# A change to a kernel

A Trainium2 kernel in raw Bass. Each change is traced through the code before it is run; then its result is given, and at the end why.

## The inputs

From the reference program:

~~~python
kernel_name = 'mk_lm_tower_d2_tok_ids768_r4_22989d'
~~~

The reference program's inputs, by name, type and shape:

~~~text
x: int32 [64, 128]
mask_BS_i1_0: int32 [64, 128]
L0_tok_tok_w: float32 [30522, 192]
L0_tok_pos_w: float32 [128, 192]
L0_tok_type_w: float32 [2, 192]
L0_tok_gamma: float32 [192]
L0_tok_beta: float32 [192]
L0_attn_Wq: float32 [192, 192]
L0_attn_bq: float32 [192]
L0_attn_Wk: float32 [192, 192]
L0_attn_bk: float32 [192]
L0_attn_Wv: float32 [192, 192]
L0_attn_bv: float32 [192]
L0_attn_Wout: float32 [192, 192]
L0_attn_bout: float32 [192]
L0_ffn_W1: float32 [8, 192, 768]
L0_ffn_b1: float32 [8, 768]
L0_ffn_W2: float32 [8, 768, 192]
L0_ffn_b2: float32 [8, 192]
L0_ffn_Wr: float32 [192, 8]
L0_ffn_br: float32 [8]
L1_attn_qkv_w: float32 [576, 192]
L1_attn_qkv_b: float32 [576]
L1_attn_out_w: float32 [192, 192]
L1_attn_out_b: float32 [192]
L1_attn_rel_pos_emb: float32 [33, 16]
L1_ffn_weights_in: float32 [21, 192]
L1_ffn_weights_out: float32 [21, 192]
~~~

## The kernel

This version passes the check below. Parts that the changes do not touch are left out, as marked.

~~~python
from contextlib import ExitStack
import numpy as np
# ... lines 3 to 8 stand in the diff
ACT = mybir.ActivationFunctionType
AX = mybir.AxisListType
T, B = 64, 128
D = 192
D1 = D - 128
NT = T * B // 128
H, DH = 12, 16
G, A = 4, 3
QS = 2
E, TOPK, I = 8, 2, 768
NI = I // 128
BLK = 256
NBLK = T * B * TOPK // BLK + E
REL = 33
MAXREL = 16
LPAD = B - 1 - MAXREL
ROWW = (2 * B - 1) * H
NODES = 21
LAST = NODES - 1
EPS = 1e-5
SCALE = DH ** -0.5
class Chain:
    def __init__(self, eng, sem):
        self.eng, self.sem, self.at, self.base, self.per = eng, sem, 0, 0, 0
    def loop(self, step, per):
        self.base, self.at = self.at + step * per, 0
    def step(self, ins):
        self.at += 1
        ins.then_inc(self.sem, 1)
    def done(self):
        self.eng.wait_ge(self.sem, self.base + self.at)
    def link(self, ins):
        self.step(ins)
        self.done()
def upto(t, tiles=NT):
    return max(0, min(t + 1, tiles)) if isinstance(t, int) else t + 1
def after(eng, sem, value):
    if not isinstance(value, int) or value > 0:
        eng.wait_ge(sem, value)
UNROLL = 4
class Step:
    def __init__(self, ages, n, half_n, p, tiles):
        self.ages, self.n, self.half_n, self.p, self.tiles = ages, n, half_n, p, tiles
    def has(self, k):
        return k in self.ages and (not isinstance(self.n, int) or 0 <= self.n - self.ages[k] < self.tiles)
    def tile(self, k):
        return self.n - self.ages[k]
    def pair(self, k):
        return self.half_n + (self.p % 2 - self.ages[k]) // 2
    def two(self, k):
        return (self.p - self.ages[k]) % 2
    def four(self, k):
        return (self.p - self.ages[k]) % 4
def pipeline(eng, ages, body, links=None, per=0, tiles=NT):
    head = UNROLL * (2 if max(ages.values()) < 8 else 3)
    for n in range(head):
        body(Step(ages, n, n // 2, n % UNROLL, tiles))
    at0 = links.at if links else 0
    with eng.Fori(0, (tiles - head) // UNROLL) as i:
        if links:
            links.base, links.at = at0 + i * (per * UNROLL), 0
        for p in range(UNROLL):
            body(Step(ages, UNROLL * i + (head + p), 2 * i + (head + p) // 2, p, tiles))
    if links:
        assert links.at == per * UNROLL, (links.at, per)
        links.base, links.at = 0, at0 + per * (tiles - head)
    for n in range(tiles, tiles + max(ages.values())):
        body(Step(ages, n, n // 2, n % UNROLL, tiles))
AGES = [dict(gather=0, emb=1, ln=2, xn=3, qk=4, v=5, s=5, pt=6, o=7, y=8, z=9, lg=10),
        dict(gather=0, emb=1, xn=2, qk=3, v=4, r=3, s=5, pt=6, o=7, y=8, z=9, lg=10)]
# ... lines 79 to 85 stand in the diff
    route_d = nc.dram_tensor("route_d", [2 * TOPK, T * B], F32).ap()
    rel_d = [nc.dram_tensor(f"rel_d{p}", [B, ROWW], F32).ap() for p in range(2)]
    with ExitStack() as ctx:
        def sb(name, shape, dt=F32):
            return ctx.enter_context(nc.sbuf_tensor(name, shape, dt))
        def two(name, shape, dt=F32):
            return [sb(f"{name}{p}", shape, dt) for p in range(2)]
        def sem(name):
            return ctx.enter_context(nc.semaphore(name))
        ps_s = ctx.enter_context(nc.psum_tensor("ps_s", [128, G, 512], F32))
        ps_t = ctx.enter_context(nc.psum_tensor("ps_t", [128, 512], F32))
        ps_q = ctx.enter_context(nc.psum_tensor("ps_q", [128, 512], F32))
        ps_k = ctx.enter_context(nc.psum_tensor("ps_k", [128, 512], F32))
        ps_v = ctx.enter_context(nc.psum_tensor("ps_v", [128, 512], F32))
        ps_pt = [ps_q, ps_k]
        ident = sb("ident", [128, 128])
        tri = sb("tri", [128, 128])
        ones = sb("ones", [128, 128])
        mhalf = sb("mhalf", [128, NT])
        epsc = sb("epsc", [128, 1])
        zrow = sb("zrow", [128, LPAD * H])
# ... lines 107 to 133 left out
        def four(name, shape, dt=F32):
# ... lines 135 to 149 left out
        zT1 = two("zT1", [D1 + 1, 128])
        mv = two("mv", [128, 2])
        mvb = two("mvb", [128, 2])
        veps = two("veps", [128, 1])
        rs = two("rs", [128, 1])
        rs2 = two("rs2", [128, 1])
        xn = two("xn", [128, D])
        xT0 = two("xT0", [128, 192])
        xT1 = two("xT1", [D1 + 1, 192])
        qT = four("qT", [128, QS, 128])
        kT = four("kT", [128, A, 128])
        vv = four("vv", [128, 2 * (H // 2) * 2 * (DH + 1)])
        score = two("score", [128, G, A, 128])
        mx = two("mx", [128, H])
        prob = two("prob", [128, H * 128])
        probT = two("probT", [128, H * 128])
        rden = two("rden", [128, H])
# ... lines 167 to 185 stand in the diff
                for j in range(6)]
        small = sb("small", [128, 12, NT])
        etab = sb("etab", [128, NBLK])
        etabi = sb("etabi", [128, NBLK], I32)
# ... lines 190 to 199 stand in the diff
            dma[name] = sem("ld_" + name)
            return dma[name]
        const_ld = dsem("const")
        N_CONST = 14
        ZROWS = 3
        ids_ld = dsem("ids")
        late_ld = dsem("late")
        pool_c = sem("pool_c")
        const_ok = sem("const_ok")
        zero_ok = sem("zero_ok")
        xs_zero = sem("xs_zero")
        rel_zero = sem("rel_zero")
        NAMES = ("idx_ok", "emb_rd", "mv_ok", "rs_ok", "mvb_ok", "rsb_ok", "pool", "dve", "xn_ok", "xT_ps",
                 "xT_sb", "q_ps", "q_sb", "k_ps", "k_sb", "r_ps", "r_sb", "pad_ok", "v_ps", "v_sb", "s_ps",
                 "s_rd", "s_sub", "p_sb", "pt_ps", "pt_sb", "o_ps", "o_sb", "oT_ps", "oT_sb", "y_ps", "y_ok",
                 "mvz_ok", "rsz_ok", "zn_ok", "zT_ps", "zT_sb", "lg_ps", "lg_sb")
        L = [{n: sem(f"L{l}_{n}") for n in NAMES} for l in range(2)]
        DMAS = ("tok", "pos", "h1", "rst", "rld")
        M = [{n: [sem(f"L{l}_{n}{p}") for p in range(2)] for n in DMAS} for l in range(2)]
        dve_c = sem("dve_c")
        spare = sem("spare")
# ... lines 221 to 224 left out
        def pool_steps(pool, l):
            S, M_, ages = L[l], M[l], AGES[l]
            src = [(idx, ids, tok, tok_w, M_["tok"])]
            if l == 1:
                src = [(idx, posi2[0], tok, ys_d, M_["tok"]), (idxb, posi2[1], posb, ys_d, M_["pos"])]
            def rsqrt(t, b, var_ok, var, out_ok, out, veps=veps):
                pool.wait_ge(S[var_ok], upto(t))
                pool.tensor_tensor(veps[b][:], var[b][:, 1:2], epsc[:], ALU.add).then_inc(S["pool"], 1)
                ch.at += 1
                pool.wait_ge(S["pool"], ch.base + ch.at)
                pool.tensor_tensor(out[b][:], veps[b][:], mhalf[:, 0:1], ALU.pow).then_inc(S[out_ok], 1)
            ch = Chain(pool, S["pool"])
            def body(st):
                if st.has("gather"):
                    t, b = st.tile("gather"), st.two("gather")
                    for ix, ids_, dst, table, ld in src:
                        after(pool, ld[b], 16 * st.pair("gather"))
                        pool.tensor_copy(ix[b][:], ids_[:, bass.ds(t, 1)]).then_inc(S["idx_ok"], 1)
                    pool.wait_ge(S["idx_ok"], len(src) * upto(t))
                    after(pool, S["emb_rd"], upto(t - 2))
                    settle(pool, spare)
                    for ix, ids_, dst, table, ld in src:
                        pool.indirect_dma_start(dst[b][:], None, table,
                                                bass.IndirectOffsetOnAxis(ap=ix[b][:], axis=0)).then_inc(ld[b], 16)
# ... lines 249 to 254 left out
                if st.has("r"):
                    t, b = st.tile("r"), st.two("r")
                    pool.wait_ge(S["r_sb"], upto(t))
# ... lines 258 to 268 left out
        def pe_steps(pe, l):
# ... lines 270 to 272 left out
            W = DH + 1
            def body(st):
# ... lines 275 to 278 left out
                def scores(j):
                    q4, a, g = st.four("s"), j // G, j % G
                    q = slice(32 * g, 32 * g + 32)
                    for c in range(128 // keys):
                        t = slice(keys * c, keys * c + keys)
                        last = pe.matmul(ps_s[t, g, a * keys:a * keys + keys], qT[q4][q, a // 2, t],
                                         kT[q4][q, a, t], start=True, stop=True)
                    if j == H - 1:
                        last.then_inc(S["s_ps"], 1)
                def queries_keys(j):
                    side, slot, chunk = int(j >= 2 * QS), j // 2, j % 2
                    b = st.two("qk")
                    if j == 0:
                        pe.wait_ge(S["xT_sb"], done("qk"))
# ... lines 293 to 297 left out
                    last = pe.matmul(bank[side][:, a * 128:a * 128 + 128], qk_w[l][chunk][:, o:o + 128],
                                     (xT0, xT1)[chunk][b][:, 0:128], start=(chunk == 0), stop=(chunk == 1))
                    if j in (2 * QS - 1, 2 * (QS + A) - 1):
                        last.then_inc(S["k_ps" if side else "q_ps"], 1)
                def out_project():
# ... lines 303 to 306 left out
                    pe_project(pe, ps_v[:, 0:D], oT0[b][:], oT1[b][:], o_w[l]).then_inc(S["y_ps"], 1)
                def values():
                    b = st.two("v")
                    pe.wait_ge(S["xT_sb"], done("v"))
# ... lines 311 to 313 left out
                    last = pe_project(pe, ps_v[:, 0:D], xT0[b][:, 0:128], xT1[b][:, 0:128], v_w[l])
                    if l == 0:
                        last = pe_project(pe, ps_v[:, D:2 * D], xT0[b][:, 64:192], xT1[b][:, 64:192], v_w[l])
                    last.then_inc(S["v_ps"], 1)
                def turn_probs(j, per):
                    b, t = st.two("pt"), st.tile("pt")
                    u = j // per
                    if j == 0:
                        pe.wait_ge(S["p_sb"], upto(t))
# ... lines 323 to 328 left out
                    last = pe.transpose(bank[u % 2][:, k * 128:k * 128 + 128], prob[b][:, j * 128:j * 128 + 128],
                                        ident[:])
                    if k == per - 1:
                        last.then_inc(S["pt_ps"], 1)
                def sums(j):
                    b, v = st.two("o"), st.four("o")
                    if l == 0:
                        r, c = j // 2, j % 2
                        o = (c * (H // 2) + r) * 2 * W
                        last = pe.matmul(ps_v[64 * c:64 * c + 64, r * 2 * W:(r + 1) * 2 * W],
                                         probT[b][:, r * 128 + 64 * c:r * 128 + 64 * c + 64],
                                         vv[v][:, o:o + 2 * W], start=True, stop=True)
                    else:
                        last = pe.matmul(ps_v[:, j * W:(j + 1) * W], probT[b][:, j * 128:j * 128 + 128],
                                         vv[v][:, j * W:(j + 1) * W], start=True, stop=True)
                    if j == H - 1:
                        last.then_inc(S["o_ps"], 1)
# ... lines 346 to 352 left out
                def turn_sums():
                    pe.wait_ge(S["o_sb"], done("y"))
                    pe_transpose(pe, ps_t, on[st.two("y")][:]).then_inc(S["oT_ps"], 1)
                def logits_of_outputs():
                    b, (w0, w1) = st.two("lg"), lg_w[l]
                    dst = ps_t[:, 256:256 + w0.shape[1]]
                    pe.wait_ge(S["zT_sb"], done("lg"))
                    pe.matmul(dst, zT0[b][:], w0[:], start=True, stop=False)
                    pe.matmul(dst, zT1[b][0:w1.shape[0], :], w1[:], start=False, stop=True).then_inc(S["lg_ps"], 1)
                def relative():
# ... lines 363 to 365 left out
                    for s, cols in enumerate((slice(0, 2 * G * REL), slice(2 * G * REL, 3 * G * REL))):
                        last = pe.matmul(ps_t[:, cols], qT[q4][:, s, :], relw[:, cols], start=True, stop=True)
                    last.then_inc(S["r_ps"], 1)
# ... lines 369 to 414 left out
                if st.has("xn"):
                    pe.wait_ge(S["xn_ok"], done("xn"))
                    pe_transpose(pe, ps_t[:, 0:256], xn[st.two("xn")][:]).then_inc(S["xT_ps"], 1)
                if st.has("z"):
                    pe.wait_ge(S["zn_ok"], done("z"))
                    pe_transpose(pe, ps_t[:, 256:512], zn[st.two("z")][:]).then_inc(S["zT_ps"], 1)
            pipeline(pe, ages, body)
        def act_steps(act, l):
# ... lines 423 to 425 left out
            def body(st):
# ... lines 427 to 434 left out
                def turned_sums():
                    if st.has("y"):
# ... lines 437 to 440 left out
                        act.activation(oT1[b][0:D1, :], ps_t[0:D1, 128:256], ACT.Copy).then_inc(S["oT_sb"], 1)
                    if st.has("lg"):
                        w = lg_w[l][0].shape[1]
                        act.wait_ge(S["lg_ps"], done("lg"))
                        act.activation(logits[:, bass.ds(st.tile("lg"), 1), 0:w],
                                       ps_t[:, 256:256 + w].rearrange("p (o e) -> p o e", o=1),
                                       ACT.Copy).then_inc(S["lg_sb"], 1)
                if st.has("pt"):
                    b = st.two("pt")
                    act.wait_ge(S["s_sub"], done("pt"))
                    act.activation(prob[b][:, 0:H * keys].rearrange("p (g a k) -> p g a k", g=G, a=A),
                                   score[b][:, :, :, 0:keys], ACT.Exp, scale=SCALE).then_inc(S["p_sb"], 1)
                if st.has("v"):
                    v = st.four("v")
                    act.wait_ge(S["v_ps"], done("v"))
                    if l == 0:
                        vb = vv[v][:].rearrange("p (c r s e) -> p c r s e", c=2, r=H // 2, s=2)
                        pv = ps_v[:, 0:2 * D].rearrange("p (w r s e) -> p w r s e", w=2, r=H // 2, s=2)
                        for c in range(2):
                            for s in range(2):
                                ins = act.activation(vb[64 * s:64 * s + 64, c, :, s, 0:DH],
                                                     pv[64 * s:64 * s + 64, 0 if s == c else 1, :, s, :], ACT.Copy)
                    else:
                        vj = vv[v][:, 0:H * (DH + 1)].rearrange("p (h e) -> p h e", h=H)
                        ins = act.activation(vj[:, :, 0:DH], ps_v[:, 0:D].rearrange("p (h e) -> p h e", h=H),
                                             ACT.Copy)
                    ins.then_inc(S["v_sb"], 1)
                turned_sums()
                if st.has("qk"):
                    q4 = st.four("qk")
                    act.wait_ge(S["q_ps"], done("qk"))
                    act.activation(qT[q4][:], bank[0][:, 0:QS * 128].rearrange("p (a t) -> p a t", a=QS),
                                   ACT.Copy).then_inc(S["q_sb"], 1)
                if st.has("qk"):
                    q4 = st.four("qk")
                    act.wait_ge(S["k_ps"], done("qk"))
                    src = bank[1][:, 0:A * 128].rearrange("p (a t) -> p a t", a=A)
                    if l == 0:
                        act.activation(kT[q4][:], src, ACT.Copy).then_inc(S["k_sb"], 1)
# ... lines 480 to 486 left out
                if st.has("r"):
# ... lines 488 to 490 left out
                    src = ps_t[:, 0:A * G * REL].rearrange("p (a g j) -> p a g j", a=A, g=G)
                    dst = rpad[b][:, LPAD:LPAD + REL, :].rearrange("p j (g a) -> p a g j", g=G)
                    for a in range(A):
                        ins = act.activation(dst[:, a], src[:, a], ACT.Copy)
                    ins.then_inc(S["r_sb"], 1)
                if st.has("pt") and npt == 3:
                    turned_probs(2)
                if st.has("xn"):
                    b = st.two("xn")
                    act.wait_ge(S["xT_ps"], done("xn"))
# ... lines 501 to 505 left out
                    act.activation(xT1[b][0:D1, 0:128], ps_t[0:D1, 128:256], ACT.Copy).then_inc(S["xT_sb"], 1)
                if st.has("z"):
# ... lines 508 to 510 left out
                    act.activation(zT1[b][0:D1, :], ps_t[0:D1, 384:512], ACT.Copy).then_inc(S["zT_sb"], 1)
            pipeline(act, ages, body)
        def dve_steps(dve, l):
            S, M_, ages = L[l], M[l], AGES[l]
            keys = 64 if l == 0 else 128
            ch = Chain(dve, S["dve"])
# ... lines 517 to 521 left out
            def body(st):
                done = lambda k: upto(st.n - ages[k])
                before2 = lambda k: upto(st.n - ages[k] - 2)
                def embed_and_normalise():
                    te, be, tl, bl = st.tile("emb"), st.two("emb"), st.tile("ln"), st.two("ln")
                    if st.has("emb"):
                        dve.wait_ge(M_["tok"][be], 16 * (st.pair("emb") + 1))
                        dve.wait_ge(M_["pos"][be], 32 * (st.pair("emb") + 1))
                        ch.step(dve.tensor_tensor(emb[be][:], tok[be][:], posb[be][:], ALU.add))
                    if st.has("ln"):
                        dve.wait_ge(S["rs_ok"], upto(tl))
                        dve.wait_ge(S["mv_ok"], upto(tl))
# ... lines 534 to 560 left out
                def outputs():
# ... lines 562 to 564 left out
                    dve.wait_ge(S["y_ps"], upto(t))
                    h = hres[:, bass.ds(t, 1), :].rearrange("p o d -> p (o d)")
                    dve.tensor_tensor(h, ps_v[:, 0:D], h, ALU.add).then_inc(S["y_ok"], 1)
                if st.has("xn"):
                    t, b = st.tile("xn"), st.two("xn")
                    dve.wait_ge(S["rsb_ok" if l == 0 else "rs_ok"], upto(t))
                    after(dve, S["xT_ps"], before2("xn"))
                    m, r = (mvb, rs2) if l == 0 else (mv, rs)
                    dve.tensor_scalar(xn[b][:].rearrange("p (o d) -> p o d", o=1), hres[:, bass.ds(t, 1), :],
                                      m[b][:, 0:1], r[b][:, 0:1], ALU.subtract, ALU.mult).then_inc(S["xn_ok"], 1)
# ... lines 575 to 577 left out
                elif st.has("emb"):
                    t, b = st.tile("emb"), st.two("emb")
                    dve.wait_ge(M_["tok"][b], 16 * (st.pair("emb") + 1))
                    dve.wait_ge(M_["pos"][b], 16 * (st.pair("emb") + 1))
# ... lines 582 to 590 left out
                if st.has("s"):
# ... lines 592 to 595 left out
                    if l == 0:
                        src = psv
                    else:
                        dve.wait_ge(M_["rld"][b], 16 * (st.pair("s") + 1))
                        for g in range(G):
                            ins = dve.tensor_tensor(sc[:, g], psv[:, g],
                                                    relb[b][:, :, 3 * g:3 * g + 3].rearrange("p s a -> p a s"),
                                                    ALU.add)
                        ins.then_inc(S["s_rd"], 1)
                        dve.wait_ge(S["s_rd"], done("s"))
                        src = sc
                    ch.link(dve.tensor_reduce(mx[b][:].rearrange("p (g a) -> p g a", g=G), src, AX.X, ALU.max))
                if st.has("z"):
                    t, b = st.tile("z"), st.two("z")
                    dve.wait_ge(S["rsz_ok"], upto(t))
                    after(dve, S["zT_ps"], before2("z"))
                    dve.tensor_scalar(zn[b][:].rearrange("p (o d) -> p o d", o=1), hres[:, bass.ds(t, 1), :],
                                      mvz[b][:, 0:1], rsz[b][:, 0:1], ALU.subtract, ALU.mult).then_inc(S["zn_ok"], 1)
# ... lines 614 to 616 left out
                if st.has("s"):
                    b = st.two("s")
                    m4 = mx[b][:].rearrange("p (g a o) -> p g a o", g=G, o=1).to_broadcast([128, G, A, keys])
                    dve.tensor_tensor(sc, src, m4, ALU.subtract).then_inc(S["s_sub"], 1)
# ... lines 621 to 628 left out
                if st.has("y"):
                    t, b = st.tile("y"), st.two("y")
                    dve.wait_ge(S["y_ok"], upto(t))
# ... lines 632 to 634 left out
        def _(sp):
            for dst, src in [(ids, ids_h), (typi, typ_h)]:
                sp.dma_start(dst[:], src).then_inc(ids_ld, 16)
            loads = [(relw, relblk), (rel32s, rel32)]
            for (c0, c1), src in [(qk_w[0], wqk0), (v_w[0], wv0), (o_w[0], wo0), (r_w, wr)]:
                loads += [(c0, src[0:128, :]), (c1, src[128:, :])]
            for dst, src in [(gam, gamma), (bet, beta), (typ0, type_w[0:1, :]), (typ1, type_w[1:2, :])]:
                sp.dma_start(dst[:], src.to_broadcast([128, D])).then_inc(const_ld, 16)
            for dst, src in loads:
                sp.dma_start(dst[:], src).then_inc(const_ld, 16)
# ... lines 645 to 649 left out
            def body(st):
                if st.has("gather"):
# ... lines 652 to 654 left out
                    for c in range(2):
                        sp.dma_start(posb[b][64 * c:64 * c + 64, :],
                                     pos_w[bass.ds(2 * t + c, 1), :].to_broadcast([64, D])).then_inc(M_["pos"][b], 16)
                    sp.dma_start(zr[bass.ds(t, 1)].rearrange("o p d -> (o p) d"), zrow[0:zr.shape[1], 0:ZROWS * D])\
                        .then_inc(xs_zero, 16)
                if st.has("y"):
                    t, b = st.tile("y"), st.two("y")
                    sp.wait_ge(S["y_ok"], upto(t))
                    settle(sp, spare)
                    for c in range(2):
                        sp.dma_start(h1_v[bass.ds(t, 1), c].rearrange("a t d -> (a t) d"),
                                     hres[64 * c:64 * c + 64, bass.ds(t, 1), :].rearrange("p o d -> p (o d)")).then_inc(M_["h1"][b], 16)
# ... lines 667 to 670 left out
        def _(pool):
            S = L[0]
            pool.memset(ident[:], 0.0).then_inc(pool_c, 1)
# ... lines 674 to 692 left out
        def _(act):
# ... lines 694 to 699 left out
            for dst, src in late:
                act.dma_start(dst, src).then_inc(late_ld, 16)
            for p in range(2):
                act.dma_start(rel_d[p][:, (LPAD + REL) * H:], zrow[:]).then_inc(rel_zero, 16)
# ... lines 704 to 706 left out
        def _(dve):
            for p in range(2):
                dve.memset(xT1[p][D1:D1 + 1, :], 1.0)
                dve.memset(zT1[p][D1:D1 + 1, :], 1.0)
                dve.memset(oT1[p][D1:D1 + 1, :], 1.0).then_inc(dve_c, 1)
# ... lines 712 to 714 left out
            for p in range(4):
                vb = vv[p][:].rearrange("p (c r s e) -> p c r s e", c=2, r=H // 2, s=2)
                for s in range(2):
                    ins = dve.memset(vb[64 * s:64 * s + 64, :, :, s, DH:DH + 1], 1.0)
                ins.then_inc(const_ok, 1)
# ... lines 720 to 722 left out
            dve.tensor_scalar(typn[:], typf[:], -1.0, 1.0, ALU.mult, ALU.add).then_inc(dve_c, 1)
            rw = relw[:].rearrange("p (a g j) -> p a g j", a=A, g=G)
            for g in range(G):
                q = slice(32 * g, 32 * g + 32)
                for a in range(A):
                    ins = dve.tensor_scalar(rw[q, a, g], rw[q, a, g], rel32s[q, a % 2:a % 2 + 1], None, ALU.subtract)
            ins.then_inc(dve_c, 1)
# ... lines 730 to 732 left out
        B_ = {n: sem("B_" + n) for n in ("g_ex", "dve", "cnt_ps", "ready", "pool", "placed", "turned_ps", "turned")}
        route_st, route_ld = sem("route_st"), sem("route_ld")
        h1_ld = [sem(f"h1_ld{c}") for c in range(4)]
        scat = [sem(f"scat{p}") for p in range(SCAT)]
        with nc.Block() as block:
            @block.sync
            def _(sp):
# ... lines 740 to 742 left out
                sp.dma_start(route2[:], route_d.rearrange("q (b t) -> b q t", b=B)).then_inc(route_ld, 16)
            @block.gpsimd
            def _(pool):
                pool.iota(etabi[:], pattern=[[BLK, NBLK]], base=0, channel_multiplier=0).then_inc(B_["pool"], 1)
                pool.iota(cnti[:], pattern=[[-1, E]], base=E, channel_multiplier=0).then_inc(B_["pool"], 1)
            @block.tensor
            def _(pe):
                pe.wait_ge(B_["ready"], 1)
                pe.matmul(ps_k[:], tri[:], bigs[5], start=True, stop=True).then_inc(B_["cnt_ps"], 1)
                pe.matmul(ps_v[:], ones[:], bigs[5], start=True, stop=True).then_inc(B_["cnt_ps"], 1)
                pe.wait_ge(B_["placed"], 1)
                for q, src in enumerate((small[:, 5, :], small[:, 6, :], wk[0][:], wk[1][:])):
                    last = pe.transpose(ps_q[0:NT, q * 128:q * 128 + 128], src, ident[:])
                last.then_inc(B_["turned_ps"], 1)
# ... lines 757 to 764 left out
            def _(dve):
                ch = Chain(dve, B_["dve"])
# ... lines 767 to 778 left out
                dve.tensor_tensor(gat, logits[:, :, 0:E], wide(col(0)), ALU.subtract).then_inc(B_["g_ex"], 1)
# ... lines 780 to 791 left out
                dve.tensor_tensor(bigs[5], bigs[0], bigs[1], ALU.add).then_inc(B_["ready"], 1)
# ... lines 793 to 818 left out
        C_ = {n: sem("C_" + n) for n in ("ready",)}
        with nc.Block() as block:
            @block.vector
            def _(dve):
                def body(n, p, k):
                    after(dve, scat[p], 32 * k)
                    dve.tensor_copy(sidx[p][0][:], posi[0][:, bass.ds(n, 1)])
                    dve.tensor_copy(sidx[p][1][:], posi[1][:, bass.ds(n, 1)])
                    dve.tensor_scalar(srow[p][:].rearrange("p (o d) -> p o d", o=1), hres[:, bass.ds(n, 1), :],
                                      mean[:, bass.ds(n, 1)], rstd[:, bass.ds(n, 1)],
                                      ALU.subtract, ALU.mult).then_inc(C_["ready"], 1)
                for p in range(SCAT):
                    body(p, p, 0)
                with dve.Fori(0, NT // SCAT - 1) as i:
                    for p in range(SCAT):
                        body(SCAT * i + (SCAT + p), p, i + 1)
            @block.gpsimd
            def _(pool):
                pool.wait_ge(xs_zero, 16 * NT)
                with pool.Fori(0, NT // SCAT) as i:
                    for p in range(SCAT):
                        for ix in sidx[p]:
                            pool.wait_ge(C_["ready"], SCAT * i + (p + 1))
                            settle(pool, spare)
                            pool.indirect_dma_start(xs_d, bass.IndirectOffsetOnAxis(ap=ix[:], axis=0),
# ... lines 844 to 855 stand in the diff
                def body(st):
                    before2 = upto(st.n - 2, NBLK)
# ... lines 858 to 871 stand in the diff
                            .then_inc(w2_ld[b], 16)
                        sp.dma_start(b2s[b], b2h[bass.ds(ex, 1), :].to_broadcast([128, D])).then_inc(w2_ld[b], 16)
                    if st.has("y"):
# ... lines 875 to 881 stand in the diff
                    sp.dma_start(hres[:, 16 * c:16 * c + 16, :], hv[:, 16 * c:16 * c + 16, :]).then_inc(h1_ld[c], 16)
                pipeline(sp, ages_d, body, tiles=NBLK)
                for p in range(2):
# ... lines 885 to 923 stand in the diff
            def _(act):
                def body(st):
# ... lines 926 to 954 stand in the diff
                S, M_ = L[1], M[1]
                sp.wait_ge(rel_zero, 32)
                def body(st):
                    if st.has("r"):
                        t, b = st.tile("r"), st.two("r")
                        sp.wait_ge(S["pad_ok"], upto(t))
                        settle(sp, spare)
                        after(sp, M_["rld"][b], 16 * st.pair("r"))
                        settle(sp, spare)
                        sp.dma_start(rel_d[b][:, 0:(LPAD + REL) * H], rpad[b][:].rearrange("p s h -> p (s h)"))\
                            .then_inc(M_["rst"][b], 16)
                        sp.wait_ge(M_["rst"][b], 16 * (st.pair("r") + 1))
                        settle(sp, spare)
                        after(sp, S["s_rd"], upto(t - 2))
                        settle(sp, spare)
                        w = ROWW - H
                        src = rel_d[b].rearrange("t w -> (t w)")[(B - 1) * H:(B - 1) * H + B * w]
                        sp.dma_start(relb[b][:].rearrange("p s h -> p (s h)"),
                                     src.rearrange("(t w) -> t w", w=w)[:, 0:B * H]).then_inc(M_["rld"][b], 16)
                pipeline(sp, AGES[1], body)
# ... lines 975 to 977 left out
                pool_steps(pool, 1)
            @block.tensor
            def _(pe):
                pe_steps(pe, 1)
            @block.scalar
            def _(act):
                act_steps(act, 1)
            @block.vector
            def _(dve):
                for p in range(4):
                    vj = vv[p][:, 0:H * (DH + 1)].rearrange("p (h e) -> p h e", h=H)
                    ins = dve.memset(vj[:, :, DH:DH + 1], 1.0)
                ins.then_inc(dve_c, 1)
                dve.wait_ge(dve_c, 10)
                dve.wait_ge(route_ld, 16)
                for k in range(TOPK):
                    dve.tensor_copy(posi2[k][:], route2[:, k, :]).then_inc(E_["posi2"], 1)
# ... lines 995 to 1000 stand in the diff
        cT4 = [prob[p][:, 128:256] for p in range(2)]
        ho4 = [score[p][:].rearrange("p g a k -> p (g a k)")[:, 0:4 * D].rearrange("p (k d) -> p k d", k=4)
               for p in range(2)]
        NM = NT // 4
        turn_bank = [ps_t, ps_q]
        def groups(eng, body):
            for m in range(2):
                body(m, m, 0)
            with eng.Fori(0, NM // 2 - 2) as i:
                for p in range(2):
                    body(2 * i + (2 + p), p, i + 1)
            for m in range(NM - 2, NM):
                body(m, m % 2, m // 2)
        with nc.Block() as block:
            @block.scalar
            def _(act):
                act.activation(fg, logits[:], ACT.Gelu).then_inc(F_["gelu"], 1)
                def body(m, p, k):
                    act.wait_ge(F_["cT_ps"], m + 1)
                    after(act, F_["o_ps"], upto(m - 2))
                    act.activation(cT4[p], turn_bank[p][:, 0:128], ACT.Copy).then_inc(F_["cT_sb"], 1)
                groups(act, body)
            @block.tensor
            def _(pe):
                def turn(m, p):
                    pe.wait_ge(F_["c_ok"], m + 1)
                    after(pe, F_["cT_sb"], upto(m - 2))
                    pe.transpose(turn_bank[p][:, 0:128], c4[p], ident[:]).then_inc(F_["cT_ps"], 1)
                def body(m, p, k):
# ... lines 1030 to 1033 left out
                    for side in range(2):
                        last = pe.matmul(ps_s[:, 2 * p + side, 0:2 * D], cT4[p],
                                         wout4[:, 2 * side:2 * side + 2, :].rearrange("p k d -> p (k d)"),
                                         start=True, stop=True)
                    last.then_inc(F_["o_ps"], 1)
# ... lines 1039 to 1041 left out
            def _(dve):
                ch = Chain(dve, F_["dve"])
# ... lines 1044 to 1071 left out
                def body(m, p, k):
# ... lines 1073 to 1076 left out
                    dve.tensor_tensor(ho4[p].rearrange("p (s k) d -> p s (k d)", s=2),
                                      ps_s[:, 2 * p:2 * p + 2, 0:2 * D],
                                      hres[:, bass.ds(4 * m, 4), :].rearrange("p (s k) d -> p s (k d)", s=2),
                                      ALU.add).then_inc(F_["o_sb"], 1)
# ... lines 1081 to 1084 left out
            def _(sp):
                ov = out.rearrange("t b d -> b t d")
                def body(m, p, k):
                    sp.wait_ge(F_["o_sb"], m + 1)
                    settle(sp, spare)
                    sp.dma_start(ov[:, bass.ds(4 * m, 4), :], ho4[p]).then_inc(out_st[p], 16)
# ... lines 1091 to 1093 left out
def rows(w, b):
    out = np.zeros((w.shape[0] + 1, w.shape[1]), np.float32)
    out[:-1] = w
    out[-1] = b
    return out
def head_slots(wq, bq, wk, bk):
    out = np.zeros((D + 1, QS + A, G, 2, DH), np.float32)
    q, k = [rows(w, b).reshape(D + 1, G, A, DH) for w, b in ((wq, bq), (wk, bk))]
    for a in range(A):
        out[:, a // 2, :, a % 2] = q[:, :, a]
        out[:, QS + a, :, a % 2] = k[:, :, a]
    return out.reshape(D + 1, (QS + A) * 128)
def laid_out(v):
    a = {k: np.asarray(x) for k, x in v.items()}
    qkv, qb = a["L1_attn_qkv_w"], a["L1_attn_qkv_b"]
    rel = a["L1_attn_rel_pos_emb"]
    relblk = np.zeros((G, 2, DH, A, G, REL), np.float32)
    rel32 = np.zeros((G, 2, DH, 2), np.float32)
    for g in range(G):
# ... lines 1113 to 1121 stand in the diff
        "tok_w": a["L0_tok_tok_w"], "pos_w": a["L0_tok_pos_w"], "type_w": a["L0_tok_type_w"],
        "gamma": a["L0_tok_gamma"].reshape(1, D), "beta": a["L0_tok_beta"].reshape(1, D),
# ... lines 1124 to 1130 stand in the diff
        "wqk1": head_slots(qkv[0:D].T, qb[0:D], qkv[D:2 * D].T, qb[D:2 * D]),
        "wv1": rows(qkv[2 * D:].T, qb[2 * D:]),
        "wo1": rows(a["L1_attn_out_w"].T, a["L1_attn_out_b"]),
        "relblk": relblk.reshape(128, A * G * REL), "rel32": rel32.reshape(128, 2),
        "win": a["L1_ffn_weights_in"].T, "wout": a["L1_ffn_weights_out"],
    }
def build(nc, arrays, dbg):
    args = [nc.dram_tensor(n, x.shape, mybir.dt.from_np(x.dtype), kind="ExternalInput").ap()
            for n, x in arrays.items()]
    out = nc.dram_tensor("out_0_dram", [T, B, D], F32, kind="ExternalOutput").ap()
    tower(nc, dbg, *args, out)
def kernel(**inputs):
    import concourse.bacc as bacc
    from concourse.bass_utils import run_bass_kernel_spmd
    arrays = {n: np.ascontiguousarray(x) for n, x in laid_out(inputs).items()}
    nc = bacc.Bacc("TRN2", target_bir_lowering=False, num_devices=1)
    build(nc, arrays, {})
    r = run_bass_kernel_spmd(nc, [arrays], core_ids=[0])
    return r.results[0]["out_0_dram"]
~~~

## The check

Each version is built for the chip and then run in the instruction-level simulator with its race detector on. The run must end, and the outputs must be finite and agree with the reference within bounds. A version can fail by a data race, a semaphore race, a deadlock, NaN or inf, wrong values, a read of memory that it has not written, or a refusal by the build. The simulator fills memory that was never written with NaN and refuses most reads of bytes that still belong to an earlier tile.

## Change 1, to the kernel above

~~~diff
--- before.py
+++ after.py
@@ -3,6 +3,7 @@
 import concourse.bass as bass
 from concourse import mybir
 F32 = mybir.dt.float32
+F32R = mybir.dt.float32r
 I32 = mybir.dt.int32
 U32 = mybir.dt.uint32
 ALU = mybir.AluOpType
@@ -79,7 +80,7 @@
 def settle(eng, spare):
     eng.sem_inc(spare, 1)
 def tower(nc, dbg, ids_h, typ_h, tok_w, pos_w, type_w, gamma, beta,
-          wqk0, wv0, wo0, w1h, w2h, b2h, wr, wqk1, wv1, wo1, relblk, rel32, win, wout, out):
+          wqk0, wv0, wo0, w1h, b1h, w2h, b2h, wr, wqk1, wv1, wo1, relblk, rel32, win, wout, out):
     h1_d = nc.dram_tensor("h1_d", [T * B, D], F32, **dbg).ap()
     xs_d = nc.dram_tensor("xs_d", [NBLK * BLK, D], F32, **dbg).ap()
     ys_d = nc.dram_tensor("ys_d", [NBLK * BLK, D], F32, **dbg).ap()
@@ -167,19 +168,12 @@
         on = two("on", [128, D])
         oT0 = two("oT0", [128, 128])
         oT1 = two("oT1", [D1 + 1, 128])
-        rpad = two("rpad", [128, LPAD + REL, H])
-        relb = two("relb", [128, B, H])
         srow = xn + zn
-        w1 = [(score[p][:].rearrange("p g a k -> p (g a k)")[:, 0:I],
-               score[p][:].rearrange("p g a k -> p (g a k)")[0:D1 + 1, I:2 * I]) for p in range(2)]
+        w1 = [[score[p][:].rearrange("p g a k -> p (g a k)")[:, c * I:(c + 1) * I] for c in range(2)]
+              for p in range(2)]
+        b1s = two("b1s", [128, NI])
         w2 = [probT[p][:, 0:NI * D].rearrange("p (c d) -> p c d", c=NI) for p in range(2)]
         hT = [prob[p][:].rearrange("p (c t) -> p c t", c=NI) for p in range(2)]
-        xs = [relb[p][:].rearrange("p s h -> p (s h)")[:, 0:2 * D].rearrange("p (s d) -> p s d", s=2)
-              for p in range(2)]
-        ys = [rpad[p][:].rearrange("p s h -> p (s h)")[:, 0:2 * D].rearrange("p (s d) -> p s d", s=2)
-              for p in range(2)]
-        xsT0 = [qT[p][:].rearrange("p a t -> p (a t)")[:, 0:BLK] for p in range(2)]
-        xsT1 = [kT[p][:].rearrange("p a t -> p (a t)")[0:D1 + 1, 0:BLK] for p in range(2)]
         b2s = [tok[p][:] for p in range(2)]
         gat = probT[1][:, 0:NT * E].rearrange("p (t e) -> p t e", e=E)
         bigs = [score[j // 3][:].rearrange("p g a k -> p (g a k)")[:, 512 * (j % 3):512 * (j % 3) + 512]
@@ -190,10 +184,6 @@
         cnt = sb("cnt", [128, 6, E])
         cnti = sb("cnti", [128, E], I32)
         etmp = probT[0][:, 0:NBLK * E].rearrange("p (j e) -> p j e", e=E)
-        fg = relb[0][:].rearrange("p s h -> p (s h)")[:, 0:NT * NODES].rearrange("p (t n) -> p t n", n=NODES)
-        fs = relb[1][:].rearrange("p s h -> p (s h)")[:, 0:NT * NODES].rearrange("p (t n) -> p t n", n=NODES)
-        fr = rpad[0][:].rearrange("p s h -> p (s h)")[:, 0:NT * NODES].rearrange("p (t n) -> p t n", n=NODES)
-        fc = sb("fc", [128, NT, 32])
         wout4 = sb("wout4", [128, 4, D])
         dma = {}
         def dsem(name):
@@ -844,12 +834,21 @@
                                                     srow[p][:], None).then_inc(scat[p], 16)
                 for p in range(SCAT):
                     pool.wait_ge(scat[p], 32 * (NT // SCAT))
-        D_ = {n: sem("D_" + n) for n in ("xT_ps", "xT_sb", "h_ps", "h_sb", "y_ps", "y_sb", "one")}
+        D_ = {n: sem("D_" + n) for n in ("xT_ps", "xhi_sb", "xlo_sb", "split", "dve", "h_ps", "h_sb", "y_ps", "y_sb")}
         w1_ld = [sem(f"w1_ld{p}") for p in range(2)]
         w2_ld = [sem(f"w2_ld{p}") for p in range(2)]
         y_st = [sem(f"y_st{p}") for p in range(2)]
         ages_d = dict(load=0, h=1, y=2)
         NH = NI // 2
+        ps_y = [ps_v, ps_k]
+        ctx_d = ExitStack()
+        def of_phase_d(name, shape, dt=F32):
+            return [ctx_d.enter_context(nc.sbuf_tensor(f"{name}{p}", shape, dt)) for p in range(2)]
+        XW = D + D1
+        xs, ys = of_phase_d("xs", [128, 2, XW]), of_phase_d("ys", [128, 2, D])
+        w1hi = list(zip(of_phase_d("w1hi_c0", [128, I], F32R), of_phase_d("w1hi_c1", [128, I], F32R)))
+        w1lo = list(zip(of_phase_d("w1lo_c0", [128, I], F32R), of_phase_d("w1lo_c1", [D1, I], F32R)))
+        xhi, xlo = of_phase_d("xhi", [128, 2 * BLK], F32R), of_phase_d("xlo", [128, BLK], F32R)
         with nc.Block() as block:
             @block.sync
             def _(sp):
@@ -858,14 +857,15 @@
                     if st.has("load"):
                         t, b = st.tile("load"), st.two("load")
                         ex = sp.value_load(etabi[0:1, bass.ds(t, 1)], min_val=0, max_val=E - 1)
-                        after(sp, D_["h_ps"], NH * before2)
+                        after(sp, D_["h_sb"], NH * before2)
                         settle(sp, spare)
-                        sp.dma_start(xs[b], xs_d[bass.ds(t * BLK, BLK), :].rearrange("(s p) d -> p s d", s=2))\
-                            .then_inc(w1_ld[b], 16)
-                        sp.dma_start(w1[b][0], w1h[bass.ds(ex, 1), 0:128, :].rearrange("o k i -> (o k) i"))\
-                            .then_inc(w1_ld[b], 16)
-                        sp.dma_start(w1[b][1], w1h[bass.ds(ex, 1), 128:, :].rearrange("o k i -> (o k) i"))\
-                            .then_inc(w1_ld[b], 16)
+                        rows_ = xs_d[bass.ds(t * BLK, BLK), :].rearrange("(s p) d -> p s d", s=2)
+                        sp.dma_start(xs[b][:, :, 0:D], rows_).then_inc(w1_ld[b], 16)
+                        sp.dma_start(xs[b][:, :, D:XW], rows_[:, :, 128:D]).then_inc(w1_ld[b], 16)
+                        loads = [(w1[b][0], w1h[bass.ds(ex, 1), 0:128, :]), (b1s[b][:], b1h[bass.ds(ex, 1)])]
+                        loads += [(w1[b][1][r:r + D1, :], w1h[bass.ds(ex, 1), 128:, :]) for r in (0, D1)]
+                        for dst, src in loads:
+                            sp.dma_start(dst, src.rearrange("o k i -> (o k) i")).then_inc(w1_ld[b], 16)
                         after(sp, D_["y_sb"], before2)
                         settle(sp, spare)
                         sp.dma_start(probT[b][:, 0:NI * D], w2h[bass.ds(ex, 1), :, :].rearrange("o k i -> (o k) i"))\
@@ -875,7 +875,7 @@
                         t, b = st.tile("y"), st.two("y")
                         sp.wait_ge(D_["y_sb"], upto(t, NBLK))
                         settle(sp, spare)
-                        sp.dma_start(ys_d[bass.ds(t * BLK, BLK), :].rearrange("(s p) d -> p s d", s=2), ys[b])\
+                        sp.dma_start(ys_d[bass.ds(t * BLK, BLK), :].rearrange("(s p) d -> p s d", s=2), ys[b][:])\
                             .then_inc(y_st[b], 16)
                 hv = h1_d.rearrange("(t b) d -> b t d", b=B)
                 for c in range(4):
@@ -885,39 +885,47 @@
                     sp.wait_ge(y_st[p], 16 * (NBLK // 2))
             @block.tensor
             def _(pe):
-                pe.wait_ge(D_["one"], 1)
                 def body(st):
                     t = st.n - 1
                     if st.has("h"):
                         b = st.two("h")
-                        pe.wait_ge(w1_ld[b], 48 * (st.pair("h") + 1))
-                        after(pe, D_["xT_sb"], upto(t - 1, NBLK))
+                        pe.wait_ge(w1_ld[b], 96 * (st.pair("h") + 1))
+                        after(pe, D_["xhi_sb"], upto(t - 1, NBLK))
+                        after(pe, D_["xlo_sb"], upto(t - 1, NBLK))
                         for s in range(2):
                             pe.transpose(ps_t[:, s * 128:s * 128 + 128], xs[b][:, s, 0:128], ident[:])
-                            last = pe.transpose(ps_t[0:D1, BLK + s * 128:BLK + s * 128 + 128], xs[b][:, s, 128:D],
+                            last = pe.transpose(ps_t[:, BLK + s * 128:BLK + s * 128 + 128], xs[b][:, s, 128:XW],
                                                 ident[:])
                         last.then_inc(D_["xT_ps"], 1)
                     if st.has("y"):
                         b = st.two("y")
                         pe.wait_ge(w2_ld[b], 32 * (st.pair("y") + 1))
-                        pe.wait_ge(D_["h_sb"], NH * upto(t - 1, NBLK))
                         after(pe, D_["y_sb"], upto(t - 2, NBLK))
-                        for s in range(2):
-                            for c in range(NI):
-                                last = pe.matmul(ps_v[:, s * D:s * D + D], hT[b][:, c, s * 128:s * 128 + 128],
-                                                 w2[b][:, c, :], start=(c == 0), stop=(c == NI - 1))
+                        for j in range(NH):
+                            pe.wait_ge(D_["h_sb"], NH * st.tile("y") + j + 1)
+                            for c in (2 * j, 2 * j + 1):
+                                for s in range(2):
+                                    last = pe.matmul(ps_y[s][:, 0:D], hT[b][:, c, s * 128:s * 128 + 128],
+                                                     w2[b][:, c, :], start=(c == 0), stop=(c == NI - 1))
                         last.then_inc(D_["y_ps"], 1)
                     if st.has("h"):
                         b = st.two("h")
-                        pe.wait_ge(D_["xT_sb"], upto(t, NBLK))
+                        pe.wait_ge(D_["xhi_sb"], upto(t, NBLK))
+                        pe.wait_ge(D_["xlo_sb"], upto(t, NBLK))
+                        pe.wait_ge(D_["split"], upto(t, NBLK))
                         for j in range(NH):
                             if not (isinstance(t, int) and t == 0):
                                 pe.wait_ge(D_["h_sb"], NH * (t - 1) + j + 1)
                             for c in (2 * j, 2 * j + 1):
                                 dst = ps_s[:, j, (c % 2) * BLK:(c % 2) * BLK + BLK]
-                                pe.matmul(dst, w1[b][0][:, c * 128:c * 128 + 128], xsT0[b], start=True, stop=False)
-                                last = pe.matmul(dst, w1[b][1][:, c * 128:c * 128 + 128], xsT1[b],
-                                                 start=False, stop=True)
+                                u = slice(c * 128, c * 128 + 128)
+                                terms = [(w1hi[b][0][:, u], xhi[b][:, 0:BLK]),
+                                         (w1lo[b][0][:, u], xhi[b][:, 0:BLK]),
+                                         (w1hi[b][0][:, u], xlo[b][:]),
+                                         (w1hi[b][1][:, u], xhi[b][:, BLK:2 * BLK]),
+                                         (w1lo[b][1][:, u], xhi[b][0:D1, BLK:2 * BLK])]
+                                for k, (w, x) in enumerate(terms):
+                                    last = pe.matmul(dst, w, x, start=(k == 0), stop=(k == len(terms) - 1))
                             last.then_inc(D_["h_ps"], 1)
                 pipeline(pe, ages_d, body, tiles=NBLK)
             @block.scalar
@@ -926,29 +934,45 @@
                     if st.has("h"):
                         t, b = st.tile("h"), st.two("h")
                         act.wait_ge(D_["xT_ps"], upto(t, NBLK))
-                        act.activation(xsT0[b], ps_t[:, 0:BLK], ACT.Copy)
-                        act.activation(xsT1[b][0:D1, :], ps_t[0:D1, BLK:2 * BLK], ACT.Copy).then_inc(D_["xT_sb"], 1)
+                        act.activation(xhi[b][:], ps_t[:], ACT.Copy).then_inc(D_["xhi_sb"], 1)
                         for j in range(NH):
                             act.wait_ge(D_["h_ps"], NH * t + j + 1)
                             after(act, D_["y_ps"], upto(t - 2, NBLK))
-                            act.activation(hT[b][:, 2 * j:2 * j + 2, :].rearrange("p c t -> p (c t)"), ps_s[:, j, :],
-                                           ACT.Gelu).then_inc(D_["h_sb"], 1)
+                            for c in (2 * j, 2 * j + 1):
+                                last = act.activation(hT[b][:, c, :], ps_s[:, j, (c % 2) * BLK:(c % 2) * BLK + BLK],
+                                                      ACT.Gelu, bias=b1s[b][:, c:c + 1])
+                            last.then_inc(D_["h_sb"], 1)
                 pipeline(act, ages_d, body, tiles=NBLK)
             @block.vector
             def _(dve):
-                for p in range(2):
-                    ins = dve.memset(xsT1[p][D1:D1 + 1, :], 1.0)
-                ins.then_inc(D_["one"], 1)
+                ch = Chain(dve, D_["dve"])
                 def body(st):
+                    if st.has("h"):
+                        t, b = st.tile("h"), st.two("h")
+                        dve.wait_ge(w1_ld[b], 96 * (st.pair("h") + 1))
+                        for c in range(2):
+                            ch.step(dve.tensor_copy(w1hi[b][c][:], w1[b][c]))
+                        ch.done()
+                        dve.tensor_tensor(w1lo[b][0][:], w1[b][0], w1hi[b][0][:].bitcast(F32), ALU.subtract)
+                        dve.tensor_tensor(w1lo[b][1][:], w1[b][1][0:D1, :], w1hi[b][1][0:D1, :].bitcast(F32),
+                                          ALU.subtract).then_inc(D_["split"], 1)
+                        dve.wait_ge(D_["xhi_sb"], upto(t, NBLK))
+                        dve.tensor_tensor(xlo[b][:], ps_t[:, 0:BLK], xhi[b][:, 0:BLK].bitcast(F32), ALU.subtract)
+                        rest = xhi[b][D1:128, BLK:2 * BLK]
+                        dve.tensor_tensor(rest, ps_t[D1:128, BLK:2 * BLK], rest.bitcast(F32), ALU.subtract)\
+                            .then_inc(D_["xlo_sb"], 1)
                     if st.has("y"):
                         t, b = st.tile("y"), st.two("y")
                         dve.wait_ge(D_["y_ps"], upto(t, NBLK))
                         after(dve, y_st[b], 16 * st.pair("y"))
-                        dve.tensor_tensor(ys[b], ps_v[:, 0:2 * D].rearrange("p (s d) -> p s d", s=2),
-                                          b2s[b].rearrange("p (o d) -> p o d", o=1).to_broadcast([128, 2, D]),
-                                          ALU.add).then_inc(D_["y_sb"], 1)
-                pipeline(dve, ages_d, body, tiles=NBLK)
+                        for s in range(2):
+                            ins = dve.tensor_tensor(ys[b][:, s, :], ps_y[s][:, 0:D], b2s[b], ALU.add)
+                        ins.then_inc(D_["y_sb"], 1)
+                pipeline(dve, ages_d, body, ch, 2, tiles=NBLK)
+        ctx_d.close()
         E_ = {"posi2": sem("E_posi2")}
+        rpad = two("rpad", [128, LPAD + REL, H])
+        relb = two("relb", [128, B, H])
         with nc.Block() as block:
             @block.sync
             def _(sp):
@@ -995,6 +1019,10 @@
                 for c in range(4):
                     dve.wait_ge(h1_ld[c], 16)
                 dve_steps(dve, 1)
+        fg = relb[0][:].rearrange("p s h -> p (s h)")[:, 0:NT * NODES].rearrange("p (t n) -> p t n", n=NODES)
+        fs = relb[1][:].rearrange("p s h -> p (s h)")[:, 0:NT * NODES].rearrange("p (t n) -> p t n", n=NODES)
+        fr = rpad[0][:].rearrange("p s h -> p (s h)")[:, 0:NT * NODES].rearrange("p (t n) -> p t n", n=NODES)
+        fc = sb("fc", [128, NT, 32])
         F_ = {n: sem("F_" + n) for n in ("gelu", "dve", "c_ok", "cT_ps", "cT_sb", "o_ps", "o_sb")}
         out_st = [sem(f"out_st{p}") for p in range(2)]
         c4 = [prob[p][:, 0:128] for p in range(2)]
@@ -1113,9 +1141,6 @@
         for j in range(A):
             relblk[g, j % 2, :, j, g, :] = rel.T
             rel32[g, j % 2, :, j % 2] = rel[REL - 1]
-    w1 = np.zeros((E, D + 1, I), np.float32)
-    w1[:, :D] = a["L0_ffn_W1"]
-    w1[:, D] = a["L0_ffn_b1"]
     return {
         "ids_h": a["x"].T.reshape(NT, 128).T,
         "typ_h": a["mask_BS_i1_0"].T.reshape(NT, 128).T,
@@ -1124,7 +1149,8 @@
         "wqk0": head_slots(a["L0_attn_Wq"].T, a["L0_attn_bq"], a["L0_attn_Wk"].T, a["L0_attn_bk"]),
         "wv0": rows(a["L0_attn_Wv"].T, a["L0_attn_bv"]),
         "wo0": rows(a["L0_attn_Wout"].T, a["L0_attn_bout"]),
-        "w1h": w1,
+        "w1h": a["L0_ffn_W1"],
+        "b1h": a["L0_ffn_b1"].reshape(E, NI, 128).transpose(0, 2, 1),
         "w2h": a["L0_ffn_W2"].reshape(E, NI, 128, D).transpose(0, 2, 1, 3).reshape(E, 128, NI * D),
         "b2h": a["L0_ffn_b2"],
         "wr": rows(a["L0_ffn_Wr"], a["L0_ffn_br"]),
~~~

### Trace

1. Diff in order.
- `F32R` is added, and `b1h` joins the signature.
- `rpad`, `relb`, `fg/fs/fr/fc` move to later lines. `w1` becomes two full 128-row chunks in `score`, `b1s` is new, and `xs/ys/xsT0/xsT1` aliases go.
- `D_` drops `xT_sb` and `one` and gains `xhi_sb`, `xlo_sb`, `split`, `dve`. `ps_y` is `[ps_v, ps_k]`. `ctx_d` allocates `xs, ys, w1hi, w1lo, xhi, xlo`.
- SP: six loads on `w1_ld[b]`, gated by `h_sb`.
- PE: wait of 96, full transposes, `y` split per `j`, five F32R terms.
- ACT: one copy to `xhi`, six Gelus with bias.
- DVE: the split, `xlo`, the `rest` rewrite, and two adds for `ys`.
- Host: `w1h` unpadded, `b1h` new.

2. Arguments and host layout. `laid_out` order is `w1h, b1h, w2h, b2h`, matching the signature. `b1h` is [8,128,6], and column c at partition p holds element 128c+p, which matches `hT[b][:, c, :]`. `b1h[bass.ds(ex, 1)]` rearranges to [128,6], the shape of `b1s`. `w1h[..., 128:, :]` has 64 rows, loaded at 0 and 64 of chunk 1. Chunks take columns 0:768 and 768:1536 of `score`'s 1536. All 128 rows are therefore written before the copies read them.

3. Load count. Two `xs` DMAs plus `w1[b][0]`, `b1s` and two halves make 6, so 96 per tile. Tiles 0 and 2 on slot 0 reach 96 and 192, and waits are `96 * (pair + 1)`. Load 2 is issued only after `h_sb >= NH * upto(0)` = 3, so the semaphore stands at 96 with PE's wait transitively met. DVE's wait of 96 precedes `split`, and PE waits for `split` before the matmuls behind `h_sb`. No foreign increment can meet either wait.

4. Is the algebra complete? `xs` columns 192:256 repeat x[128:192], so transpose 1 puts x in rows 0:64 and again in 64:128. ACT rounds all of `ps_t` into `xhi`. DVE replaces rows 64:128 of the second half by x minus hi. `w1hi[b][1]` holds hi weights twice, so its term gives hi·hi plus hi·lo; `w1lo[b][1]` times `xhi[b][0:D1]` gives lo·hi. Chunk 0 has the same three as separate terms. Only lo·lo is missing, which is second order. Bias moved into `ACT.Gelu, bias=`; the Trainium skill (ScalarE activation page) gives func(scale·in+bias), so the ones row is no longer needed.

5. Does DVE read its own unfinished output? `w1hi` copies go through `ch.step` twice, then `ch.done()`. Head: n=0..7 has `h` for seven tiles, 14 increments. `NBLK` = 72, the loop makes 16 trips of 8, and `links.base = 14 + 8i` with `at` reaching 8 satisfies the assert. Afterwards `at` = 14+128 = 142, and the tail tile 71 waits 144. Increments total 72·2 = 144. `rest` was written by ACT, and `xhi_sb` is awaited. Same-engine hazard closed by these waits.

6. Slot reuse. Tile 2's DVE copy into `w1hi[0]` waits 192 on `w1_ld[0]`; that load waited `h_sb >= 3`, hence all `h_ps` of tile 0, hence PE's reads. `w1lo[0]` and `b1s[0]` follow the same chain, ACT's last bias read preceding `h_sb`. `xhi[0]` for tile 2 waits `xT_ps >= 3`, whose transposes follow tile 1's and tile 0's matmuls; the PSUM page says matmuls complete in program order. `xlo[0]` comes after `xhi_sb`, later still.

7. PSUM. `ps_t`: ACT reads first, DVE waits `xhi_sb`, and the next transposes wait both `xhi_sb` and `xlo_sb` of t-1, so no two engines share it. `ps_s[:, j]`: tile t waits `NH*(t-1)+j+1`; tile 1, j=0 waits 4-3 = 1, the right value. The second half's `start=True` clears bits only after the first half's five terms closed. `ps_y`: the two interleaved groups lie in different banks, so neither start clears the other. PE waits `y_sb >= upto(t-2)`; at n=3 that is 1, tile 0, and it writes tile 1. Both adds precede the increment. No collision appears.

8. Deadlock, step n=3. SP load 3 waits `h_sb` of tile 1 (3·2 = 6), then `y_sb` of tile 1. DVE reaches y(1) after h(2), which needs load 2, already issued. PE does transposes(2), y(1), h(2); y(1) needs `h_sb` 4..6 from tile 1, issued at n=2. ACT for tile 2 needs `y_ps >= 1`. The tail n=72, 73 uses integer clamps: h(71), y(70), y(71), `h_sb` up to 216 = 3·72. No cycle.

9. Operands. `rest` takes PSUM partition 64 and SBUF partition 64; the `w1`/`w1hi` subtractions both start at 0, so the quadrant warning does not apply. Each add reads one PSUM operand. F32R pairs with F32R in all five terms, written as F32R by ACT or DVE. The output is 256 columns.

10. Space. Removed before phase D: `rpad` 13824, `relb` 12288, `fc` 8192, total 34304. Added: `xs` 4096, `ys` 3072, `w1hi` 12288, `w1lo` 12288, `xhi` 4096, `xlo` 2048, `b1s` about 48, total near 37936. The peak grows about 3.6 KB. `hres` 49152, three 12288 buffers and the printed rest suggest a peak a few KB under 208 KiB, but lines 107 to 149 are partly left out, so the total cannot be formed. This stays a residual risk.

11. Moved buffers. `rpad` and `relb` are closures first needed by layer 1's `r`; phase D ends with SP waiting `y_st` and the block end. Previously `ys` overlaid `rpad` columns 0:384, inside the 1332-column pad, so the pad had to be filled after phase D already. `relb` is filled by `rld`. `fg` needs 1344 of 1536 columns. Semaphores come to about 150, against the 256 on the core, of which some are reserved.

12. Weighing: every count closes. The riskiest new access is DVE's in-place rewrite of `xhi[b][D1:128, BLK:2*BLK]`, closed by `dve.wait_ge(D_["xhi_sb"], ...)` before and PE's `pe.wait_ge(D_["xlo_sb"], ...)` after. Space is the main doubt, with F32R handling next. The forecast is a pass.

Verdict before the run: it passes the check (chance of passing: 80 in 100).

### Result

The version passed the check.

## Why change 1 passed

A near version was refused by the build:

~~~text
AssertionError: ran out of SBUF while allocating tensor wout4 (dt.float32[128, 4, 192]); need 3072B, have 1824B (base=227520, top=229344)
  line 1172, in kernel: build(nc, arrays, {})
  line 1166, in build: tower(nc, dbg, *args, out)
  line 203, in tower: wout4 = sb("wout4", [128, 4, D])
  line 91, in sb: return ctx.enter_context(nc.sbuf_tensor(name, shape, dt))
~~~

From that version to this one (the hunks that bear on the fault; 6 others are left out):

~~~diff
--- before.py
+++ after.py
@@ -169,22 +169,10 @@
         oT0 = two("oT0", [128, 128])
         oT1 = two("oT1", [D1 + 1, 128])
-        rpad = two("rpad", [128, LPAD + REL, H])
-        relb = two("relb", [128, B, H])
         srow = xn + zn
-        def flat2(buf, lo, n):
-            return buf[:].rearrange("p s h -> p (s h)")[:, lo:lo + n]
         w1 = [[score[p][:].rearrange("p g a k -> p (g a k)")[:, c * I:(c + 1) * I] for c in range(2)]
               for p in range(2)]
-        w1hi = [(flat2(relb[p], 2 * D, I).bitcast(F32R), sb(f"w1hi1{p}", [128, I], F32R)[:]) for p in range(2)]
-        w1lo = [(flat2(rpad[p], 2 * D, I).bitcast(F32R), sb(f"w1lo1{p}", [D1, I], F32R)[:]) for p in range(2)]
-        xhi = [flat2(rpad[p], 2 * D + I, 2 * BLK).bitcast(F32R) for p in range(2)]
-        xlo = [flat2(relb[p], 2 * D + I, BLK).bitcast(F32R) for p in range(2)]
         b1s = two("b1s", [128, NI])
         w2 = [probT[p][:, 0:NI * D].rearrange("p (c d) -> p c d", c=NI) for p in range(2)]
         hT = [prob[p][:].rearrange("p (c t) -> p c t", c=NI) for p in range(2)]
-        xs = [relb[p][:].rearrange("p s h -> p (s h)")[:, 0:2 * D].rearrange("p (s d) -> p s d", s=2)
-              for p in range(2)]
-        ys = [rpad[p][:].rearrange("p s h -> p (s h)")[:, 0:2 * D].rearrange("p (s d) -> p s d", s=2)
-              for p in range(2)]
         b2s = [tok[p][:] for p in range(2)]
         gat = probT[1][:, 0:NT * E].rearrange("p (t e) -> p t e", e=E)
@@ -197,8 +185,4 @@
         cnti = sb("cnti", [128, E], I32)
         etmp = probT[0][:, 0:NBLK * E].rearrange("p (j e) -> p j e", e=E)
-        fg = relb[0][:].rearrange("p s h -> p (s h)")[:, 0:NT * NODES].rearrange("p (t n) -> p t n", n=NODES)
-        fs = relb[1][:].rearrange("p s h -> p (s h)")[:, 0:NT * NODES].rearrange("p (t n) -> p t n", n=NODES)
-        fr = rpad[0][:].rearrange("p s h -> p (s h)")[:, 0:NT * NODES].rearrange("p (t n) -> p t n", n=NODES)
-        fc = sb("fc", [128, NT, 32])
         wout4 = sb("wout4", [128, 4, D])
         dma = {}
@@ -857,4 +841,13 @@
         ages_d = dict(load=0, h=1, y=2)
         NH = NI // 2
+        ps_y = [ps_v, ps_k]
+        ctx_d = ExitStack()
+        def of_phase_d(name, shape, dt=F32):
+            return [ctx_d.enter_context(nc.sbuf_tensor(f"{name}{p}", shape, dt)) for p in range(2)]
+        XW = D + D1
+        xs, ys = of_phase_d("xs", [128, 2, XW]), of_phase_d("ys", [128, 2, D])
+        w1hi = list(zip(of_phase_d("w1hi_c0", [128, I], F32R), of_phase_d("w1hi_c1", [128, I], F32R)))
+        w1lo = list(zip(of_phase_d("w1lo_c0", [128, I], F32R), of_phase_d("w1lo_c1", [D1, I], F32R)))
+        xhi, xlo = of_phase_d("xhi", [128, 2 * BLK], F32R), of_phase_d("xlo", [128, BLK], F32R)
         with nc.Block() as block:
             @block.sync
@@ -972,9 +966,12 @@
                         dve.wait_ge(D_["y_ps"], upto(t, NBLK))
                         after(dve, y_st[b], 16 * st.pair("y"))
-                        dve.tensor_tensor(ys[b], ps_v[:, 0:2 * D].rearrange("p (s d) -> p s d", s=2),
-                                          b2s[b].rearrange("p (o d) -> p o d", o=1).to_broadcast([128, 2, D]),
-                                          ALU.add).then_inc(D_["y_sb"], 1)
+                        for s in range(2):
+                            ins = dve.tensor_tensor(ys[b][:, s, :], ps_y[s][:, 0:D], b2s[b], ALU.add)
+                        ins.then_inc(D_["y_sb"], 1)
                 pipeline(dve, ages_d, body, ch, 2, tiles=NBLK)
+        ctx_d.close()
         E_ = {"posi2": sem("E_posi2")}
+        rpad = two("rpad", [128, LPAD + REL, H])
+        relb = two("relb", [128, B, H])
         with nc.Block() as block:
             @block.sync
@@ -1023,4 +1020,8 @@
                     dve.wait_ge(h1_ld[c], 16)
                 dve_steps(dve, 1)
+        fg = relb[0][:].rearrange("p s h -> p (s h)")[:, 0:NT * NODES].rearrange("p (t n) -> p t n", n=NODES)
+        fs = relb[1][:].rearrange("p s h -> p (s h)")[:, 0:NT * NODES].rearrange("p (t n) -> p t n", n=NODES)
+        fr = rpad[0][:].rearrange("p s h -> p (s h)")[:, 0:NT * NODES].rearrange("p (t n) -> p t n", n=NODES)
+        fc = sb("fc", [128, NT, 32])
         F_ = {n: sem("F_" + n) for n in ("gelu", "dve", "c_ok", "cT_ps", "cT_sb", "o_ps", "o_sb")}
         out_st = [sem(f"out_st{p}") for p in range(2)]
~~~

Space is where this change could most easily have broken. The near version kept `rpad`, `relb` and `fc` for the whole kernel and also added persistent `w1hi1` and `w1lo1`. Its build stopped at `wout4`: base 227520, top 229344, 1824 B left, 3072 B needed.

Here `rpad` (13824 B), `relb` (12288) and `fc` (8192) are created after phase D, and the persistent F32R halves (12288) are gone. That takes 46592 B off the base, leaving 180928, or 184000 with `wout4`. The `of_phase_d` buffers add 4096 + 3072 + 12288 + 12288 + 4096 + 2048 = 37888, for 221888, which is 7456 B under the top. `ctx_d.close()` then frees them, and `rpad`, `relb` and `fc` bring the later total to 218304. Without that close, 221888 + 26112 would exceed the top (not run).

The deciding rule is the allocator's stated top, from the message.

The data path holds through `dve.wait_ge(D_["xhi_sb"], upto(t, NBLK))` before the in-place `rest` and PE's `xlo_sb` and `split` waits. The two `ps_y` groups lie in separate banks, so neither start clears the other's bits.

On a chip. No chip run of this version is shown, and a pass in the simulator leaves that open.

The trace in hindsight. Steps 3 to 8 decided the synchronisation; their counts recompute: 96 per load, 144 on the chain, 216 on `h_sb`.

Step 10 is right in substance in "a peak a few KB under 208 KiB": the phase D buffers end at 221888, which is 7456 B under the top of 229344. Its 34304 removed and growth near 3.6 KB are right. That peak could only be pinned with the near version's message, since lines are left out; the step rested partly on a guess.

Step 11's claim that the pad "had to be filled after phase D already" is an inference, since the fill stands in left-out lines; it follows from `ys` overlaying the pad in a version that passed.

The result settles the space doubt and, for the simulator, the F32R operands.

To carry over. When a change replaces aliases by buffers scoped to one phase, sum the live bytes at each phase separately and check that the scope closes before the later buffers are created. Then check the waits around any in-place rewrite that another engine reads.
